# A change to a kernel

A Trainium2 kernel in raw Bass. Each change is traced through the code before it is run; then its result is given, and at the end why.

## The inputs

From the reference program:

~~~python
kernel_name = 'mk_audio_tower_d1_tok_audfeat256_c0a4a2'
~~~

The reference program's inputs, by name, type and shape:

~~~text
x: float32 [128, 1000, 16]
L0_tok_W: float32 [256, 256]
L0_tok_b: float32 [256]
L0_tok_gamma: float32 [256]
L0_tok_beta: float32 [256]
L0_attn_Wq: float32 [256, 256]
L0_attn_bq: float32 [256]
L0_attn_Wk: float32 [256, 256]
L0_attn_bk: float32 [256]
L0_attn_Wv: float32 [256, 256]
L0_attn_bv: float32 [256]
L0_attn_scale: float32 [1]
L0_ffn_router_w1: float32 [256, 128]
L0_ffn_router_b1: float32 [128]
L0_ffn_router_w2: float32 [128, 6]
L0_ffn_router_b2: float32 [6]
L0_ffn_expert_w1: float32 [6, 256, 256]
L0_ffn_expert_b1: float32 [6, 256]
L0_ffn_expert_w2: float32 [6, 256, 256]
L0_ffn_expert_b2: float32 [6, 256]
L0_ffn_expert_w3: float32 [6, 256, 256]
L0_ffn_expert_b3: float32 [6, 256]
~~~

## The kernel

This version passes the check below. Parts that the changes do not touch are left out, as marked.

~~~python
from contextlib import ExitStack
import numpy as np
import concourse.bass as bass
from concourse import mybir
F32 = mybir.dt.float32
F32R = mybir.dt.float32r
BF16 = mybir.dt.bfloat16
I32 = mybir.dt.int32
U32 = mybir.dt.uint32
ALU = mybir.AluOpType
ACT = mybir.ActivationFunctionType
AX_X = mybir.AxisListType.X
P = 128
BATCH, SEQ, FEAT = 128, 1000, 16
PATCH, STRIDE = 16, 8
TOK = (SEQ - PATCH) // STRIDE + 1
ROWS_X = SEQ * FEAT // P
D = 256
DC = D // P
NE, TOPK = 6, 2
E8 = 8
EPS = 1e-5
GB = 4
G = BATCH // GB
GT = GB * TOK
NTOK = BATCH * TOK
DEPTH = 5
RING = 3
TILE = 512
TB = TILE // P
REGION = NTOK + TILE
NT = (NTOK * TOPK + NE * (TILE - 1)) // TILE
REC = D + E8 + 1
SLOTS = 4
AHEAD = 2
NCHUNK = NE * 3 * DC
assert NCHUNK == G + DEPTH - 1
SMALL = 2 * DC + D + E8
LN1_N, AV_N, TOPK_N, POS_N = 25, 14, 25, 4
ADDED = 16 * TB
def wait(eng, sem, value):
    if value <= 0:
        return
    eng.wait_ge(sem, value)
def wait_apart(eng, sem, value, passed):
    eng.wait_ge(sem, value)
    eng.sem_inc(passed, 1)
def audio_tower(nc, x, tok_w, tok_b, tok_gamma, tok_beta, wq, bq, wk, bk, wv, bv, scale,
                rw1, rb1, rw2, rb2, eweights, esmall, out):
    with ExitStack() as ctx:
        def sb(name, shape, dt=F32):
            return ctx.enter_context(nc.sbuf_tensor(name, shape, dt))
        def sem(name):
            return ctx.enter_context(nc.semaphore(name))
        banks = [ctx.enter_context(nc.psum_tensor(f"bank{i}", [P, 512], F32)) for i in range(8)]
        rows_dram = nc.dram_tensor("expert_rows", [NE * REGION + TILE, REC], F32, kind="Internal").ap()
        split_dram = nc.dram_tensor("split_weights", [NCHUNK, P, 2 * D], F32, kind="Internal").ap()
        ident = sb("ident", [P, P])
        before = sb("before", [P, P], BF16)
# ... lines 60 to 72 left out
        pad_rows = sb("pad_rows", [P, TB, REC])
        h = sb("h", [P, RING, GB, D])
        rec = sb("rec", [P, RING, GB, REC])
# ... lines 76 to 90 left out
        place = sb("place", [P, RING, GB + 1, E8])
# ... lines 92 to 102 left out
        t_ge, t_prod = sb("t_ge", [1, NT, E8]), sb("t_prod", [1, NT, E8])
        t_row, t_exp, t_load = sb("t_row", [1, NT]), sb("t_exp", [1, NT]), sb("t_load", [1, NT])
        pad_at = sb("pad_at", [1, E8], I32)
        row_tab, exp_tab, load_tab = (sb(n, [1, NT], I32) for n in ("row_tab", "exp_tab", "load_tab"))
        t_seq, t_half, t_new = sb("t_seq", [1, NT]), sb("t_half", [1, NT + 1]), sb("t_new", [1, NT])
        add_tab = sb("add_tab", [1, NT], I32)
        w_sb = [sb(f"w_sb{i}", [P, 3, DC, 2, D], F32R) for i in range(SLOTS)]
        small = sb("small", [P, SLOTS, SMALL])
        xg = sb("xg", [P, SLOTS, TB, REC])
        with ExitStack() as part_a:
            def sba(name, shape, dt=F32):
                return part_a.enter_context(nc.sbuf_tensor(name, shape, dt))
# ... lines 115 to 137 left out
        gcol = sb("gcol", [P, 2, TB])
        S = {n: sem(n) for n in (
            "tok_loaded", "const_loaded", "pool_const", "dve_const", "invs", "proj_high", "proj_low", "bias_zero",
            "w_high", "w_low", "dummy_cleared", "xT_high", "xT_low", "xn1T_low", "tok_ps", "ln1", "rstd1", "rstd2", "rstd3", "xn1_ready", "xn1T_ps", "xn1T_sb",
            "qk_ps", "qk_sb", "v_ps", "v_ready", "scores_ps", "score_max", "probs_ready", "pT_ps", "pT_sb",
            "av_ps", "av", "xn2_ready", "xn2T_ps", "xn2T_sb", "rh_ps", "rh_sb", "logits_ps", "topk", "gate_exp",
            "pos_ps", "pos", "table", "pads_written", "routed",
            "txT_ps", "tx_act", "tx_lo", "h1_ps", "h1_v", "h1_split", "h2_ps", "h2_v", "h2_split",
            "tail_kept", "y_ps", "y_dve", "y_gated", "dve_passed", "pool_passed", "sp_passed", "first_loaded")}
        x_loaded = [sem(f"x_loaded{i}") for i in range(RING)]
        h2_stored = [sem(f"h2_stored{i}") for i in range(RING)]
        scattered = [sem(f"scattered{i}") for i in range(RING)]
        raw_loaded = [sem(f"raw_loaded{i}") for i in range(RING)]
        w_stored = [sem(f"w_stored{i}") for i in range(RING)]
        rows_loaded = [sem(f"rows_loaded{i}") for i in range(SLOTS)]
        w_loaded = [sem(f"w_loaded{i}") for i in range(SLOTS)]
        y_added = [sem(f"y_added{i}") for i in range(2)]
        N_TOK = 16 * 3
        N_CONST = 16 * 14
        def uses(slot):
            return (G - slot + RING - 1) // RING
        def pipeline(step):
            def straight(it):
                def group_of(s):
                    g = it - s
                    return (g, g % RING, g // RING) if 0 <= g < G else None
                step(it, group_of)
            for it in range(G + DEPTH - 1):
                straight(it)
        def slot_of(it, group_of):
            return it % RING, it // RING
        def bank_read(eng, *uses):
            for s, g, count in uses:
                if 0 <= g < G:
                    eng.wait_ge(s, count)
                    return
        def landed(t, slot, rnd):
            return (rnd * (SLOTS // 2) + slot // 2 + 1) * ADDED if t >= 0 else 0
        def tiles(step):
            for t in range(NT + 1):
                step(t, t % SLOTS, t // SLOTS)
        block = ctx.enter_context(nc.Block())
        @block.sync
        def _(sp):
            def const(dst, src):
                sp.dma_start(dst, src).then_inc(S["const_loaded"], 16)
            def load_x(g, slot):
                wait(sp, S["xT_low"], g - RING + 1)
                sp.dma_start(x_in[:, slot, :], x[:, bass.ds(g * (GB * ROWS_X), GB * ROWS_X)]
                             ).then_inc(x_loaded[slot], 16)
            def load_chunk(n, slot, rnd):
                wait(sp, S["w_low"], n - RING + 1)
                sp.dma_start(raw_w[:, slot, :], eweights[bass.ds(n, 1), :, :].rearrange("o p n -> (o p) n")
                             ).then_inc(raw_loaded[slot], 16)
# ... lines 192 to 200 left out
            const(rb2_bc[:], rb2.to_broadcast([P, NE]))
            const(rb1_col[:], rb1)
            load_chunk(0, 0, 0)
            sp.wait_ge(S["pool_const"], 8)
            sp.dma_start(out[NTOK:NTOK + TILE, :].rearrange("(p j) n -> p j n", p=P),
                         pad_rows[:, :, 0:D]).then_inc(S["dummy_cleared"], 16)
            sp.dma_start(rows_dram[NE * REGION:NE * REGION + TILE, :].rearrange("(p j) n -> p (j n)", p=P),
                         pad_rows[:].rearrange("p j n -> p (j n)")).then_inc(S["dummy_cleared"], 16)
            def step(it, group_of):
                slot_it, rnd_it = slot_of(it, group_of)
                if it + 1 < G:
                    load_x(it + 1, (slot_it + 1) % RING)
                if it + 1 < NCHUNK:
                    load_chunk(it + 1, (slot_it + 1) % RING, rnd_it)
                sp.wait_ge(S["w_low"], it + 1)
                sp.wait_ge(S["w_high"], it + 1)
                sp.dma_start(split_dram[bass.ds(it, 1), :, :].rearrange("o p n -> (o p) n"),
                             half_w[:, slot_it, :, :].rearrange("p b n -> p (b n)").bitcast(F32)
                             ).then_inc(w_stored[slot_it], 16)
                if G - 1 <= it < G - 1 + AHEAD:
                    slot = it - (G - 1)
                    for i in range(RING):
                        sp.wait_ge(w_stored[i], 16 * (3 * DC // RING))
                    sp.dma_start(w_sb[slot][:].rearrange("p a c b n -> p (a c) (b n)").bitcast(F32),
                                 split_dram[0:3 * DC, :, :].rearrange("q p n -> p q n")).then_inc(S["first_loaded"], 16)
                    sp.dma_start(small[:, slot, :], esmall[0, :, :]).then_inc(S["first_loaded"], 16)
                if group_of(2):
                    g, slot, rnd = group_of(2)
                    sp.wait_ge(S["av"], g * AV_N + 1 + GB)
                    sp.dma_start(out[bass.ds(g * GT, GT), :].rearrange("(b p) n -> p b n", p=TOK),
                                 h[0:TOK, slot, :, :]).then_inc(h2_stored[slot], 16)
            pipeline(step)
            sp.wait_ge(S["table"], 1)
            for e in range(NE):
                at = sp.value_load(pad_at[0:1, e:e + 1], min_val=0, max_val=NE * REGION)
                sp.dma_start(rows_dram[bass.ds(at, TILE), :].rearrange("(p j) n -> p (j n)", p=P),
                             pad_rows[:].rearrange("p j n -> p (j n)")).then_inc(S["pads_written"], 16)
            sp.wait_ge(S["table"], 14)
            for i in range(RING):
                sp.wait_ge(w_stored[i], 16 * (NCHUNK // RING))
            def expert_of(t):
                return (sp.value_load(exp_tab[0:1, bass.ds(t, 1)], min_val=0, max_val=NE - 1),
                        sp.value_load(load_tab[0:1, bass.ds(t, 1)], min_val=0, max_val=1))
            def load_weights(slot, expert, fresh):
                sp.dma_start(w_sb[slot][:].rearrange("p a c b n -> p (a c) (b n)").bitcast(F32),
                             split_dram[bass.ds(expert * (3 * DC), 3 * DC), :, :].rearrange("q p n -> p q n"),
                             cond=fresh != 0).then_inc(w_loaded[slot], 16)
                sp.dma_start(small[:, slot, :], esmall[bass.ds(expert, 1), :, :].rearrange("o p n -> (o p) n"),
                             cond=fresh != 0).then_inc(w_loaded[slot], 16)
            def row_of(t):
                return sp.value_load(row_tab[0:1, bass.ds(t, 1)], min_val=0, max_val=NE * REGION)
            def load_rows(slot, row):
                sp.dma_start(xg[:, slot, :, :].rearrange("p j n -> p (j n)"),
                             rows_dram[bass.ds(row, TILE), :].rearrange("(p j) n -> p (j n)", p=P)
                             ).then_inc(rows_loaded[slot], 16)
            sp.wait_ge(S["first_loaded"], 32 * AHEAD)
            load_weights(0, *expert_of(0))
            first_rows = [row_of(t) for t in range(SLOTS)]
            first_experts = [expert_of(t) for t in range(1, SLOTS)]
            for i in range(RING):
                sp.wait_ge(h2_stored[i], 16 * uses(i))
                sp.wait_ge(scattered[i], 16 * GB * TOPK * uses(i))
            sp.wait_ge(S["dummy_cleared"], 32)
            sp.wait_ge(S["pads_written"], 16 * NE)
            sp.sem_inc(S["routed"], 1)
            load_rows(0, first_rows[0])
            for t in range(1, SLOTS):
                load_rows(t, first_rows[t])
                load_weights(t, *first_experts[t - 1])
            def load_tile(t, slot, rnd):
                if t < SLOTS or t >= NT:
                    return
                wait_apart(sp, S["txT_ps"], (t - SLOTS + 1) * 2, S["sp_passed"])
                wait_apart(sp, S["tail_kept"], (t - SLOTS + 1) * 2, S["sp_passed"])
                load_rows(slot, row_of(t))
                wait_apart(sp, S["y_dve"], (t - SLOTS + 1) * 4, S["sp_passed"])
                load_weights(slot, *expert_of(t))
            tiles(load_tile)
            for i in range(2):
                sp.wait_ge(y_added[i], (NT - i + 1) // 2 * ADDED)
        @block.gpsimd
        def _(pool):
            done = S["pool_const"]
            pool.memset(ident[:], 0.0).then_inc(done, 1)
            pool.memset(before[:], 0.0).then_inc(done, 1)
            pool.memset(ones[:], 1.0).then_inc(done, 1)
            pool.memset(pad_rows[:], 0.0).then_inc(done, 1)
            pool.wait_ge(done, 4)
            pool.affine_select(out=ident[:], in_=ident[:], compare_op=ALU.not_equal, fill=1.0, base=0,
                               pattern=[[-1, P]], channel_multiplier=1).then_inc(done, 1)
            pool.affine_select(out=before[:], in_=before[:], compare_op=ALU.is_ge, fill=1.0, base=0,
                               pattern=[[-1, P]], channel_multiplier=1).then_inc(done, 1)
# ... lines 293 to 312 left out
            def inverse_std(which, ready, g):
                pool.tensor_scalar(vareps[0:TOK, which, :], mv[0:TOK, which, :, 1], EPS, None,
                                   ALU.add).then_inc(ready, 1)
                pool.wait_ge(ready, g * 2 + 1)
                pool.tensor_tensor(rstd[0:TOK, which, :], vareps[0:TOK, which, :], neghalf[0:TOK, :],
                                   ALU.pow).then_inc(ready, 1)
            def scatter(slot, pieces):
                for n in pieces:
                    j, k = divmod(n, TOPK)
                    pool.indirect_dma_start(
                        rows_dram, bass.IndirectOffsetOnAxis(ap=row_i[0:TOK, slot, j, k:k + 1], axis=0),
                        rec[0:TOK, slot, j, :], None).then_inc(scattered[slot], 16)
            def step(it, group_of):
                x0, x2, x4, x5 = (group_of(s) for s in (0, 2, 4, 5))
                if x0:
                    g, slot, rnd = x0
                    wait_apart(pool, S["ln1"], g * LN1_N + 2 * GB, S["pool_passed"])
                    inverse_std(0, S["rstd1"], g)
                if x5:
                    scatter(x5[1], range(3, 6))
                if x0:
                    g, slot, rnd = x0
                    wait(pool, S["xn1_ready"], g * GB)
                    wait_apart(pool, S["ln1"], g * LN1_N + 6 * GB, S["pool_passed"])
                    inverse_std(1, S["rstd2"], g)
                if x5:
                    scatter(x5[1], range(6, 8))
                if x2:
                    g, slot, rnd = x2
                    wait(pool, S["xn2_ready"], g * GB)
                    wait_apart(pool, S["av"], g * AV_N + 1 + 3 * GB, S["pool_passed"])
                    inverse_std(2, S["rstd3"], g)
                if x4:
                    g, slot, rnd = x4
                    pool.wait_ge(S["pos"], (g + 1) * POS_N)
                    pool.wait_ge(S["topk"], (g + 1) * TOPK_N)
                    wait_apart(pool, S["xn2_ready"], (g + 1) * GB, S["pool_passed"])
                    scatter(slot, range(3 if g < G - 1 else GB * TOPK))
            pipeline(step)
            pool.wait_ge(S["routed"], 1)
            pool.wait_ge(S["table"], 15)
            def add_tile(t, slot, rnd):
                if t == 0:
                    return
                s = (slot - 1) % SLOTS
                ys = (slot - 1) % 2
                if t in (2, 3):
                    pool.wait_ge(y_added[1 - ys], ADDED)
                elif t > 3:
                    at = pool.value_load(add_tab[0:1, bass.ds(t - 1, 1)], min_val=ADDED, max_val=NT * ADDED)
                    pool.wait_ge(y_added[1 - ys], at)
                wait_apart(pool, S["y_gated"], t * TB, S["pool_passed"])
                for j in range(TB):
                    pool.indirect_dma_start(
                        out, bass.IndirectOffsetOnAxis(ap=tail[:, s, j, E8:].bitcast(I32), axis=0),
                        yo[:, ys, j, :], None, compute_op=ALU.add).then_inc(y_added[ys], 16)
            tiles(add_tile)
        @block.tensor
        def _(pe):
            pe.wait_ge(S["pool_const"], 19)
            def product(bank, lhs, rhs, first, last):
                for n, (a, b) in enumerate(((0, 0), (0, 1), (1, 0))):
                    mm = pe.matmul(bank, lhs[a], rhs[b], start=(first and n == 0), stop=(last and n == 2))
                return mm
            def step(it, group_of):
# ... lines 378 to 445 left out
                if x4:
# ... lines 447 to 450 left out
                    W = GB * E8
# ... lines 452 to 512 left out
            def turn(t, slot, rnd):
                pe.wait_ge(rows_loaded[slot], rnd * 16 + 16)
                for c in range(DC):
                    wait(pe, S["tx_act"], t * 4 - 3 + c)
                    for j in range(TB):
                        mm = pe.transpose(banks[c][:, j * P:(j + 1) * P], xg[:, slot, j, c * P:(c + 1) * P], ident[:])
                    mm.then_inc(S["txT_ps"], 1)
            def layer(slot, n, bank, hi, lo, read, count, done):
                w = w_sb[slot]
                for m in range(DC):
                    wait(pe, read, count + m)
                    for c in range(DC):
                        for p, (wh, act) in enumerate(((0, hi), (0, lo), (1, hi))):
                            mm = pe.matmul(banks[bank + m][:], w[:, n, c, wh, m * P:(m + 1) * P], act[:, c, :],
                                           start=(c == 0 and p == 0), stop=(c == DC - 1 and p == 2))
                    mm.then_inc(done, 1)
            def tile_step(t, slot, rnd):
                if t < NT:
                    pe.wait_ge(w_loaded[slot], rnd * 32 + 32)
                    pe.wait_ge(S["tx_lo"], t * 2 + 2)
                    pe.wait_ge(S["tx_act"], t * 4 + 4)
                    layer(slot, 0, 2, x_hi, x_lo, S["h1_v"], t * 2 - 1, S["h1_ps"])
                if t + 1 < NT:
                    nxt = (slot + 1) % SLOTS
                    turn(t + 1, nxt, rnd + (slot + 1) // SLOTS)
                if t >= 1:
                    w = w_sb[(slot - 1) % SLOTS]
                    pe.wait_ge(S["h2_split"], t * 4)
                    for b in range(2):
                        wait(pe, S["y_dve"], (t - 1) * 4 - 1 + b)
                        for j in (2 * b, 2 * b + 1):
                            for c in range(DC):
                                for p, (act, wh) in enumerate(((h2_hi, 0), (h2_lo, 0), (h2_hi, 1))):
                                    mm = pe.matmul(banks[6 + b][:, (j % 2) * D:(j % 2 + 1) * D],
                                                   act[:, c, j * P:(j + 1) * P], w[:, 2, c, wh, :],
                                                   start=(c == 0 and p == 0), stop=(c == DC - 1 and p == 2))
                        mm.then_inc(S["y_ps"], 1)
                if t < NT:
                    pe.wait_ge(S["h1_split"], t * 4 + 4)
                    layer(slot, 1, 4, h1_hi, h1_lo, S["h2_v"], t * 2 - 1, S["h2_ps"])
            turn(0, 0, 0)
            tiles(tile_step)
        @block.scalar
        def _(act):
            def const(dst, src):
                act.dma_start(dst, src).then_inc(S["const_loaded"], 16)
# ... lines 559 to 565 left out
            def high_halves(n):
                act.activation(proj[n][:, 0, :, :], proj_raw[n][:], ACT.Identity).then_inc(S["proj_high"], 1)
            def high_bias(n):
                for r in (0, 32):
                    act.activation(bias_row[n][r:r + 1, :], bias_raw[n][r:r + 1, :], ACT.Identity
                                   ).then_inc(S["proj_high"], 1)
            act.wait_ge(S["tok_loaded"], N_TOK)
            act.wait_ge(S["pool_const"], 19)
            high_halves("tok")
            high_bias("tok")
            def step(it, group_of):
# ... lines 577 to 663 left out
                                       banks[6 + pair][0:TOK, :].rearrange("p (b n) -> p b n", b=2),
                                       ACT.Identity).then_inc(S["v_ready"], 1)
            pipeline(step)
            def read_rows(t):
                for c in range(DC):
                    act.wait_ge(S["txT_ps"], t * 2 + c + 1)
                    if c == 0:
                        wait(act, S["tx_lo"], t * 2)
                    act.activation(xv[:, c, :], banks[c][:], ACT.Identity).then_inc(S["tx_act"], 1)
                for c in range(DC):
                    act.wait_ge(S["tx_act"], t * 4 + 1 + c)
                    act.activation(x_hi[:, c, :], xv[:, c, :], ACT.Identity).then_inc(S["tx_act"], 1)
            def tile_step(t, slot, rnd):
                if t < NT:
                    for m in range(DC):
                        if m == 0:
                            act.wait_ge(w_loaded[slot], rnd * 32 + 32)
                        act.wait_ge(S["h1_ps"], t * 2 + m + 1)
                        wait(act, S["h1_split"], t * 4 - 2 + 2 * m)
                        act.activation(h1v[:, m, :], banks[2 + m][:], ACT.Relu,
# ... lines 684 to 701 left out
        def _(v):
            def low_halves(n, high):
                v.wait_ge(S["proj_high"], high)
                v.tensor_tensor(proj[n][:, 1, :, :], proj_raw[n][:], proj[n][:, 0, :, :].bitcast(F32),
                                ALU.subtract).then_inc(S["proj_low"], 1)
            def low_bias(n, high):
                v.wait_ge(S["proj_high"], high)
                v.tensor_tensor(bias_row[n][32:33, :], bias_raw[n][32:33, :], bias_row[n][32:33, :].bitcast(F32),
                                ALU.subtract).then_inc(S["proj_low"], 1)
            v.wait_ge(S["tok_loaded"], N_TOK)
            v.wait_ge(S["pool_const"], 19)
            low_halves("tok", 1)
            low_bias("tok", 3)
            R = slice(0, TOK)
            def embedded(j):
                return banks[6 + j // 2][R, (j % 2) * D:(j % 2 + 1) * D]
# ... lines 718 to 727 left out
            def step(it, group_of):
# ... lines 729 to 765 left out
                if x4:
# ... lines 767 to 771 left out
                    v.tensor_tensor(place[R, slot, :, :],
                                    banks[4][R, 0:(GB + 1) * E8].rearrange("p (b e) -> p b e", e=E8),
                                    carry.unsqueeze(1).to_broadcast([TOK, GB + 1, E8]), ALU.add).then_inc(S["pos"], 1)
                if x0:
                    g, slot, rnd = x0
                    at = g * LN1_N
                    v.wait_ge(S["rstd1"], g * 2 + 2)
                    for j in range(GB):
                        v.scalar_tensor_tensor(out=y[R, j, :], in0=embedded(j), scalar=mv[R, 0, j, 0:1],
# ... lines 781 to 798 left out
                    v.tensor_reduce(rowf[R, :, :], placed[R, :, :, :], AX_X, ALU.add).then_inc(S["pos"], 1)
                    v.wait_ge(S["pos"], at + 3)
                    wait(v, scattered[slot], rnd * (16 * GB * TOPK))
                    v.tensor_copy(row_i[R, slot, :, :], rowf[R, :, :]).then_inc(S["pos"], 1)
# ... lines 803 to 828 left out
            def group(col):
                return col.unsqueeze(2).to_broadcast([TOK, GB, E8])
# ... lines 831 to 885 left out
            def made(ins):
                ins.then_inc(s, 1)
                n[0] += 1
                v.wait_ge(s, n[0])
# ... lines 890 to 901 left out
            made(v.tensor_reduce(t_row[:], t_prod[:, :, 0:NE], AX_X, ALU.add))
            made(v.scalar_tensor_tensor(out=t_row[:], in0=t_iota[:], scalar=float(TILE), in1=t_row[:],
                                        op0=ALU.mult, op1=ALU.add))
            made(v.tensor_scalar(row_tab[:], t_row[:], float(NE * REGION), None, ALU.min))
            made(v.tensor_reduce(t_exp[:], t_ge[:, :, 0:NE - 1], AX_X, ALU.add))
            v.tensor_copy(exp_tab[:], t_exp[:])
            v.tensor_scalar(t_load[:, 0:AHEAD], t_exp[:, 0:AHEAD], 0.0, None, ALU.not_equal)
            v.memset(t_load[:, AHEAD:SLOTS], 1.0)
            v.tensor_tensor(t_load[:, SLOTS:NT], t_exp[:, SLOTS:NT], t_exp[:, 0:NT - SLOTS], ALU.not_equal
                            ).then_inc(S["dve_const"], 1)
            v.wait_ge(S["dve_const"], 1)
            v.tensor_copy(load_tab[:], t_load[:]).then_inc(s, 1)
            v.tensor_tensor(t_seq[:], t_exp[:], t_ge[:, :, NE - 1], ALU.add).then_inc(S["dve_const"], 1)
            v.wait_ge(S["dve_const"], 2)
            v.tensor_tensor(t_new[:, 1:NT], t_seq[:, 1:NT], t_seq[:, 0:NT - 1], ALU.not_equal
                            ).then_inc(S["dve_const"], 1)
            v.wait_ge(S["dve_const"], 3)
            v.tensor_tensor(t_new[:, 1:NT], t_new[:, 1:NT], t_ge[:, 1:NT, NE - 1], ALU.max).then_inc(S["dve_const"], 1)
            v.wait_ge(S["dve_const"], 4)
            v.scalar_tensor_tensor(out=t_new[:, 1:NT], in0=t_new[:, 1:NT], scalar=float(ADDED), in1=t_half[:, 1:NT],
                                   op0=ALU.mult, op1=ALU.add).then_inc(S["dve_const"], 1)
            v.wait_ge(S["dve_const"], 5)
            v.tensor_copy(add_tab[:, 1:NT], t_new[:, 1:NT]).then_inc(S["table"], 1)
            def split_low(lo, val, hi, ready):
                v.tensor_tensor(lo, val, hi.bitcast(F32), ALU.subtract).then_inc(ready, 1)
# ... lines 927 to 929 left out
                v.tensor_copy(tail[:, slot, :, 0:E8], xg[:, slot, :, D:D + E8]).then_inc(S["tail_kept"], 1)
# ... lines 931 to 941 left out
            def tile_step(t, slot, rnd):
# ... lines 943 to 946 left out
                if t >= 1:
                    p, ys = (slot - 1) % SLOTS, (slot - 1) % 2
                    at = (t - 1) * 4
                    wait(v, S["y_gated"], (t - 2) * TB)
                    wait(v, y_added[ys], landed(t - 3, (slot - 3) % SLOTS, rnd - (1 if slot < 3 else 0)))
                    v.wait_ge(w_loaded[p], (rnd - (1 if p == SLOTS - 1 else 0)) * 32 + 32)
                    v.tensor_tensor(gsel[:], tail[:, p, :, 0:E8],
                                    small[:, p, 2 * DC + D:SMALL].unsqueeze(1).to_broadcast([P, TB, E8]),
                                    ALU.mult).then_inc(S["y_dve"], 1)
                    v.wait_ge(S["y_dve"], at + 1)
                    v.tensor_reduce(gcol[:, ys, :], gsel[:], AX_X, ALU.add).then_inc(S["y_dve"], 1)
# ... lines 958 to 967 left out
def kernel(**inputs):
# ... lines 969 to 971 left out
    def columns(v):
        return np.moveaxis(v.reshape(*v.shape[:-1], DC, P), -1, -2)
    onehot = np.broadcast_to(np.eye(NE, E8, dtype=np.float32)[:, None, :], (NE, P, E8))
    small = np.concatenate([columns(a["L0_ffn_expert_b1"]), columns(a["L0_ffn_expert_b2"]),
                            np.broadcast_to(a["L0_ffn_expert_b3"][:, None, :], (NE, P, D)), onehot], axis=2)
# ... lines 977 to 990 left out
    for name, v in arrays.items():
        v = np.ascontiguousarray(v)
        feeds[f"in_{name}"] = v
        args.append(nc.dram_tensor(f"in_{name}", v.shape, mybir.dt.from_np(v.dtype), kind="ExternalInput").ap())
    out = nc.dram_tensor("out", [NTOK + TILE, D], F32, kind="ExternalOutput").ap()
    audio_tower(nc, *args, out)
    r = run(nc, [feeds], core_ids=[0])
    return r.results[0]["out"][:NTOK].reshape(BATCH, TOK, D)
~~~

## The check

Each version is built for the chip and then run in the instruction-level simulator with its race detector on. The run must end, and the outputs must be finite and agree with the reference within bounds. A version can fail by a data race, a semaphore race, a deadlock, NaN or inf, wrong values, a read of memory that it has not written, or a refusal by the build. The simulator fills memory that was never written with NaN and refuses most reads of bytes that still belong to an earlier tile.

## Change 1, to the kernel above

~~~diff
--- before.py
+++ after.py
@@ -32,12 +32,17 @@
 NT = (NTOK * TOPK + NE * (TILE - 1)) // TILE
 REC = D + E8 + 1
 SLOTS = 4
+WSLOTS = 2
 AHEAD = 2
 NCHUNK = NE * 3 * DC
 assert NCHUNK == G + DEPTH - 1
 SMALL = 2 * DC + D + E8
 LN1_N, AV_N, TOPK_N, POS_N = 25, 14, 25, 4
 ADDED = 16 * TB
+SPARE = NT - NTOK * TOPK // TILE
+LAST = 3
+ALL_SENT, ALL_PADS = 16 * LAST * GB * TOPK, 16 * NE
+ROWS_AT, EXPERTS_AT, ADDS_AT = 16, 18, 19
 def wait(eng, sem, value):
     if value <= 0:
         return
@@ -53,7 +58,7 @@
         def sem(name):
             return ctx.enter_context(nc.semaphore(name))
         banks = [ctx.enter_context(nc.psum_tensor(f"bank{i}", [P, 512], F32)) for i in range(8)]
-        rows_dram = nc.dram_tensor("expert_rows", [NE * REGION + TILE, REC], F32, kind="Internal").ap()
+        rows_dram = nc.dram_tensor("expert_rows", [NE * REGION + SPARE * TILE, REC], F32, kind="Internal").ap()
         split_dram = nc.dram_tensor("split_weights", [NCHUNK, P, 2 * D], F32, kind="Internal").ap()
         ident = sb("ident", [P, P])
         before = sb("before", [P, P], BF16)
@@ -104,9 +109,13 @@
         t_row, t_exp, t_load = sb("t_row", [1, NT]), sb("t_exp", [1, NT]), sb("t_load", [1, NT])
         pad_at = sb("pad_at", [1, E8], I32)
         row_tab, exp_tab, load_tab = (sb(n, [1, NT], I32) for n in ("row_tab", "exp_tab", "load_tab"))
+        t_wload, wload_tab = sb("t_wload", [1, NT]), sb("wload_tab", [1, NT], I32)
+        t_seen, t_more, t_room = sb("t_seen", [1, E8]), sb("t_more", [1, E8]), sb("t_room", [1, SLOTS, NE - 1])
+        t_left, t_need = sb("t_left", [1, SLOTS]), sb("t_need", [1, 2, SLOTS])
+        need_tab = sb("need_tab", [1, 2, SLOTS], I32)
         t_seq, t_half, t_new = sb("t_seq", [1, NT]), sb("t_half", [1, NT + 1]), sb("t_new", [1, NT])
         add_tab = sb("add_tab", [1, NT], I32)
-        w_sb = [sb(f"w_sb{i}", [P, 3, DC, 2, D], F32R) for i in range(SLOTS)]
+        w_sb = [sb(f"w_sb{i}", [P, 3, DC, 2, D], F32R) for i in range(WSLOTS)]
         small = sb("small", [P, SLOTS, SMALL])
         xg = sb("xg", [P, SLOTS, TB, REC])
         with ExitStack() as part_a:
@@ -141,7 +150,7 @@
             "w_high", "w_low", "dummy_cleared", "xT_high", "xT_low", "xn1T_low", "tok_ps", "ln1", "rstd1", "rstd2", "rstd3", "xn1_ready", "xn1T_ps", "xn1T_sb",
             "qk_ps", "qk_sb", "v_ps", "v_ready", "scores_ps", "score_max", "probs_ready", "pT_ps", "pT_sb",
             "av_ps", "av", "xn2_ready", "xn2T_ps", "xn2T_sb", "rh_ps", "rh_sb", "logits_ps", "topk", "gate_exp",
-            "pos_ps", "pos", "table", "pads_written", "routed",
+            "pos_ps", "pos", "table", "late_sent", "pads_written", "seen",
             "txT_ps", "tx_act", "tx_lo", "h1_ps", "h1_v", "h1_split", "h2_ps", "h2_v", "h2_split",
             "tail_kept", "y_ps", "y_dve", "y_gated", "dve_passed", "pool_passed", "sp_passed", "first_loaded")}
         x_loaded = [sem(f"x_loaded{i}") for i in range(RING)]
@@ -150,7 +159,8 @@
         raw_loaded = [sem(f"raw_loaded{i}") for i in range(RING)]
         w_stored = [sem(f"w_stored{i}") for i in range(RING)]
         rows_loaded = [sem(f"rows_loaded{i}") for i in range(SLOTS)]
-        w_loaded = [sem(f"w_loaded{i}") for i in range(SLOTS)]
+        w_loaded = [[sem(f"w{n + 1}_loaded{i}") for n in range(3)] for i in range(WSLOTS)]
+        small_loaded = [sem(f"small_loaded{i}") for i in range(SLOTS)]
         y_added = [sem(f"y_added{i}") for i in range(2)]
         N_TOK = 16 * 3
         N_CONST = 16 * 14
@@ -164,6 +174,12 @@
                 step(it, group_of)
             for it in range(G + DEPTH - 1):
                 straight(it)
+        def write_pads(eng, experts):
+            eng.wait_ge(S["table"], 1)
+            for e in experts:
+                at = eng.value_load(pad_at[0:1, e:e + 1], min_val=0, max_val=NE * REGION)
+                eng.dma_start(rows_dram[bass.ds(at, TILE), :].rearrange("(p j) n -> p (j n)", p=P),
+                              pad_rows[:].rearrange("p j n -> p (j n)")).then_inc(S["pads_written"], 16)
         def slot_of(it, group_of):
             return it % RING, it // RING
         def bank_read(eng, *uses):
@@ -171,6 +187,8 @@
                 if 0 <= g < G:
                     eng.wait_ge(s, count)
                     return
+        def fetched(slot, rnd):
+            return (rnd * (SLOTS // WSLOTS) + slot // WSLOTS + 1) * 16
         def landed(t, slot, rnd):
             return (rnd * (SLOTS // 2) + slot // 2 + 1) * ADDED if t >= 0 else 0
         def tiles(step):
@@ -201,13 +219,20 @@
             const(rb2_bc[:], rb2.to_broadcast([P, NE]))
             const(rb1_col[:], rb1)
             load_chunk(0, 0, 0)
-            sp.wait_ge(S["pool_const"], 8)
-            sp.dma_start(out[NTOK:NTOK + TILE, :].rearrange("(p j) n -> p j n", p=P),
-                         pad_rows[:, :, 0:D]).then_inc(S["dummy_cleared"], 16)
-            sp.dma_start(rows_dram[NE * REGION:NE * REGION + TILE, :].rearrange("(p j) n -> p (j n)", p=P),
-                         pad_rows[:].rearrange("p j n -> p (j n)")).then_inc(S["dummy_cleared"], 16)
+            def spare_rows():
+                for i in range(2):
+                    sp.dma_start(out[NTOK + i * TILE:NTOK + (i + 1) * TILE, :].rearrange("(p j) n -> p j n", p=P),
+                                 pad_rows[:, :, 0:D]).then_inc(S["dummy_cleared"], 16)
+                for i in range(SPARE):
+                    at = NE * REGION + i * TILE
+                    src = pad_rows[:] if i % 2 == 0 else xg[:, 0, :, :]
+                    sp.dma_start(rows_dram[at:at + TILE, :].rearrange("(p j) n -> p (j n)", p=P),
+                                 src.rearrange("p j n -> p (j n)")).then_inc(S["dummy_cleared"], 16)
+            sp.wait_ge(S["pool_const"], 19)
             def step(it, group_of):
                 slot_it, rnd_it = slot_of(it, group_of)
+                if it == DEPTH:
+                    spare_rows()
                 if it + 1 < G:
                     load_x(it + 1, (slot_it + 1) % RING)
                 if it + 1 < NCHUNK:
@@ -230,52 +255,72 @@
                     sp.dma_start(out[bass.ds(g * GT, GT), :].rearrange("(b p) n -> p b n", p=TOK),
                                  h[0:TOK, slot, :, :]).then_inc(h2_stored[slot], 16)
             pipeline(step)
-            sp.wait_ge(S["table"], 1)
-            for e in range(NE):
-                at = sp.value_load(pad_at[0:1, e:e + 1], min_val=0, max_val=NE * REGION)
-                sp.dma_start(rows_dram[bass.ds(at, TILE), :].rearrange("(p j) n -> p (j n)", p=P),
-                             pad_rows[:].rearrange("p j n -> p (j n)")).then_inc(S["pads_written"], 16)
-            sp.wait_ge(S["table"], 14)
-            for i in range(RING):
-                sp.wait_ge(w_stored[i], 16 * (NCHUNK // RING))
+            write_pads(sp, range(NE // 2))
             def expert_of(t):
-                return (sp.value_load(exp_tab[0:1, bass.ds(t, 1)], min_val=0, max_val=NE - 1),
-                        sp.value_load(load_tab[0:1, bass.ds(t, 1)], min_val=0, max_val=1))
-            def load_weights(slot, expert, fresh):
-                sp.dma_start(w_sb[slot][:].rearrange("p a c b n -> p (a c) (b n)").bitcast(F32),
-                             split_dram[bass.ds(expert * (3 * DC), 3 * DC), :, :].rearrange("q p n -> p q n"),
-                             cond=fresh != 0).then_inc(w_loaded[slot], 16)
-                sp.dma_start(small[:, slot, :], esmall[bass.ds(expert, 1), :, :].rearrange("o p n -> (o p) n"),
-                             cond=fresh != 0).then_inc(w_loaded[slot], 16)
+                return sp.value_load(exp_tab[0:1, bass.ds(t, 1)], min_val=0, max_val=NE - 1)
+            def load_layers(t, layers):
+                expert = expert_of(t)
+                fresh = sp.value_load(wload_tab[0:1, bass.ds(t, 1)], min_val=0, max_val=1)
+                for n in layers:
+                    sp.dma_start(w_sb[t % WSLOTS][:, n, :, :, :].rearrange("p c b n -> p c (b n)").bitcast(F32),
+                                 split_dram[bass.ds(expert * (3 * DC) + n * DC, DC), :, :].rearrange("q p n -> p q n"),
+                                 cond=fresh != 0).then_inc(w_loaded[t % WSLOTS][n], 16)
+            def load_small(t):
+                expert = expert_of(t)
+                fresh = sp.value_load(load_tab[0:1, bass.ds(t, 1)], min_val=0, max_val=1)
+                sp.dma_start(small[:, t % SLOTS, :], esmall[bass.ds(expert, 1), :, :].rearrange("o p n -> (o p) n"),
+                             cond=fresh != 0).then_inc(small_loaded[t % SLOTS], 16)
             def row_of(t):
-                return sp.value_load(row_tab[0:1, bass.ds(t, 1)], min_val=0, max_val=NE * REGION)
+                return sp.value_load(row_tab[0:1, bass.ds(t, 1)], min_val=0, max_val=NE * REGION + (SPARE - 1) * TILE)
             def load_rows(slot, row):
                 sp.dma_start(xg[:, slot, :, :].rearrange("p j n -> p (j n)"),
                              rows_dram[bass.ds(row, TILE), :].rearrange("(p j) n -> p (j n)", p=P)
                              ).then_inc(rows_loaded[slot], 16)
+            def first_tile_rows(t):
+                row = row_of(t)
+                for i, (of, every) in enumerate(((S["late_sent"], ALL_SENT), (S["pads_written"], ALL_PADS))):
+                    need = sp.value_load(need_tab[0:1, i, t:t + 1], min_val=16, max_val=every)
+                    wait_apart(sp, of, need, S["sp_passed"])
+                load_rows(t, row)
+            for i in range(RING):
+                sp.wait_ge(scattered[i], 16 * GB * TOPK * len(range(i, G - LAST, RING)))
+            sp.wait_ge(S["dummy_cleared"], 16 * (2 + SPARE))
+            sp.wait_ge(S["table"], ROWS_AT)
+            first_tile_rows(0)
+            sp.wait_ge(S["table"], EXPERTS_AT)
             sp.wait_ge(S["first_loaded"], 32 * AHEAD)
-            load_weights(0, *expert_of(0))
-            first_rows = [row_of(t) for t in range(SLOTS)]
-            first_experts = [expert_of(t) for t in range(1, SLOTS)]
             for i in range(RING):
-                sp.wait_ge(h2_stored[i], 16 * uses(i))
-                sp.wait_ge(scattered[i], 16 * GB * TOPK * uses(i))
-            sp.wait_ge(S["dummy_cleared"], 32)
-            sp.wait_ge(S["pads_written"], 16 * NE)
-            sp.sem_inc(S["routed"], 1)
-            load_rows(0, first_rows[0])
-            for t in range(1, SLOTS):
-                load_rows(t, first_rows[t])
-                load_weights(t, *first_experts[t - 1])
-            def load_tile(t, slot, rnd):
-                if t < SLOTS or t >= NT:
-                    return
-                wait_apart(sp, S["txT_ps"], (t - SLOTS + 1) * 2, S["sp_passed"])
-                wait_apart(sp, S["tail_kept"], (t - SLOTS + 1) * 2, S["sp_passed"])
-                load_rows(slot, row_of(t))
-                wait_apart(sp, S["y_dve"], (t - SLOTS + 1) * 4, S["sp_passed"])
-                load_weights(slot, *expert_of(t))
-            tiles(load_tile)
+                sp.wait_ge(w_stored[i], 16 * (NCHUNK // RING))
+            load_small(0)
+            load_layers(0, range(3))
+            first_tile_rows(1)
+            load_small(1)
+            load_layers(1, range(3))
+            for t in range(2, SLOTS):
+                first_tile_rows(t)
+                load_small(t)
+            sp.wait_ge(S["late_sent"], ALL_SENT)
+            sp.wait_ge(S["pads_written"], ALL_PADS)
+            def next_rows(t):
+                if t < NT:
+                    wait_apart(sp, S["txT_ps"], (t - SLOTS + 1) * 2, S["sp_passed"])
+                    wait_apart(sp, S["tail_kept"], (t - SLOTS + 1) * 2, S["sp_passed"])
+                    load_rows(t % SLOTS, row_of(t))
+            next_rows(SLOTS)
+            for t in range(NT):
+                if t + WSLOTS < NT:
+                    wait_apart(sp, S["h1_ps"], (t + 1) * 2, S["sp_passed"])
+                    load_layers(t + WSLOTS, (0,))
+                next_rows(t + SLOTS + 1)
+                if 1 <= t < NT - 1:
+                    wait_apart(sp, S["y_ps"], t * 2, S["sp_passed"])
+                    load_layers(t + 1, (2,))
+                if 1 <= t < NT - SLOTS + 1:
+                    wait_apart(sp, S["y_dve"], t * 4, S["sp_passed"])
+                    load_small(t + SLOTS - 1)
+                if t + WSLOTS < NT:
+                    wait_apart(sp, S["h2_ps"], (t + 1) * 2, S["sp_passed"])
+                    load_layers(t + WSLOTS, (1,))
             for i in range(2):
                 sp.wait_ge(y_added[i], (NT - i + 1) // 2 * ADDED)
         @block.gpsimd
@@ -285,7 +330,10 @@
             pool.memset(before[:], 0.0).then_inc(done, 1)
             pool.memset(ones[:], 1.0).then_inc(done, 1)
             pool.memset(pad_rows[:], 0.0).then_inc(done, 1)
-            pool.wait_ge(done, 4)
+            pool.memset(xg[:, 0, :, :], 0.0).then_inc(done, 1)
+            pool.wait_ge(done, 5)
+            pool.iota(xg[:, 0, :, D + E8:REC].bitcast(I32).rearrange("p j o -> p (j o)"), [[1, TB]], base=NTOK + TILE,
+                      channel_multiplier=TB).then_inc(done, 1)
             pool.affine_select(out=ident[:], in_=ident[:], compare_op=ALU.not_equal, fill=1.0, base=0,
                                pattern=[[-1, P]], channel_multiplier=1).then_inc(done, 1)
             pool.affine_select(out=before[:], in_=before[:], compare_op=ALU.is_ge, fill=1.0, base=0,
@@ -316,12 +364,13 @@
                 pool.wait_ge(ready, g * 2 + 1)
                 pool.tensor_tensor(rstd[0:TOK, which, :], vareps[0:TOK, which, :], neghalf[0:TOK, :],
                                    ALU.pow).then_inc(ready, 1)
-            def scatter(slot, pieces):
+            def scatter(g, slot, pieces):
+                sent = scattered[slot] if g < G - LAST else S["late_sent"]
                 for n in pieces:
                     j, k = divmod(n, TOPK)
                     pool.indirect_dma_start(
                         rows_dram, bass.IndirectOffsetOnAxis(ap=row_i[0:TOK, slot, j, k:k + 1], axis=0),
-                        rec[0:TOK, slot, j, :], None).then_inc(scattered[slot], 16)
+                        rec[0:TOK, slot, j, :], None).then_inc(sent, 16)
             def step(it, group_of):
                 x0, x2, x4, x5 = (group_of(s) for s in (0, 2, 4, 5))
                 if x0:
@@ -329,14 +378,14 @@
                     wait_apart(pool, S["ln1"], g * LN1_N + 2 * GB, S["pool_passed"])
                     inverse_std(0, S["rstd1"], g)
                 if x5:
-                    scatter(x5[1], range(3, 6))
+                    scatter(x5[0], x5[1], range(3, 6))
                 if x0:
                     g, slot, rnd = x0
                     wait(pool, S["xn1_ready"], g * GB)
                     wait_apart(pool, S["ln1"], g * LN1_N + 6 * GB, S["pool_passed"])
                     inverse_std(1, S["rstd2"], g)
                 if x5:
-                    scatter(x5[1], range(6, 8))
+                    scatter(x5[0], x5[1], range(6, 8))
                 if x2:
                     g, slot, rnd = x2
                     wait(pool, S["xn2_ready"], g * GB)
@@ -347,10 +396,12 @@
                     pool.wait_ge(S["pos"], (g + 1) * POS_N)
                     pool.wait_ge(S["topk"], (g + 1) * TOPK_N)
                     wait_apart(pool, S["xn2_ready"], (g + 1) * GB, S["pool_passed"])
-                    scatter(slot, range(3 if g < G - 1 else GB * TOPK))
+                    scatter(g, slot, range(3 if g < G - 1 else GB * TOPK))
             pipeline(step)
-            pool.wait_ge(S["routed"], 1)
-            pool.wait_ge(S["table"], 15)
+            for i in range(RING):
+                pool.wait_ge(h2_stored[i], 16 * uses(i))
+            pool.wait_ge(S["dummy_cleared"], 16 * (2 + SPARE))
+            pool.wait_ge(S["table"], ADDS_AT)
             def add_tile(t, slot, rnd):
                 if t == 0:
                     return
@@ -369,7 +420,7 @@
             tiles(add_tile)
         @block.tensor
         def _(pe):
-            pe.wait_ge(S["pool_const"], 19)
+            pe.wait_ge(S["pool_const"], 21)
             def product(bank, lhs, rhs, first, last):
                 for n, (a, b) in enumerate(((0, 0), (0, 1), (1, 0))):
                     mm = pe.matmul(bank, lhs[a], rhs[b], start=(first and n == 0), stop=(last and n == 2))
@@ -518,7 +569,7 @@
                         mm = pe.transpose(banks[c][:, j * P:(j + 1) * P], xg[:, slot, j, c * P:(c + 1) * P], ident[:])
                     mm.then_inc(S["txT_ps"], 1)
             def layer(slot, n, bank, hi, lo, read, count, done):
-                w = w_sb[slot]
+                w = w_sb[slot % WSLOTS]
                 for m in range(DC):
                     wait(pe, read, count + m)
                     for c in range(DC):
@@ -528,7 +579,7 @@
                     mm.then_inc(done, 1)
             def tile_step(t, slot, rnd):
                 if t < NT:
-                    pe.wait_ge(w_loaded[slot], rnd * 32 + 32)
+                    pe.wait_ge(w_loaded[slot % WSLOTS][0], fetched(slot, rnd))
                     pe.wait_ge(S["tx_lo"], t * 2 + 2)
                     pe.wait_ge(S["tx_act"], t * 4 + 4)
                     layer(slot, 0, 2, x_hi, x_lo, S["h1_v"], t * 2 - 1, S["h1_ps"])
@@ -536,7 +587,9 @@
                     nxt = (slot + 1) % SLOTS
                     turn(t + 1, nxt, rnd + (slot + 1) // SLOTS)
                 if t >= 1:
-                    w = w_sb[(slot - 1) % SLOTS]
+                    w = w_sb[(slot - 1) % WSLOTS]
+                    pe.wait_ge(w_loaded[(slot - 1) % WSLOTS][2],
+                               fetched((slot - 1) % SLOTS, rnd - (1 if slot == 0 else 0)))
                     pe.wait_ge(S["h2_split"], t * 4)
                     for b in range(2):
                         wait(pe, S["y_dve"], (t - 1) * 4 - 1 + b)
@@ -548,6 +601,7 @@
                                                    start=(c == 0 and p == 0), stop=(c == DC - 1 and p == 2))
                         mm.then_inc(S["y_ps"], 1)
                 if t < NT:
+                    pe.wait_ge(w_loaded[slot % WSLOTS][1], fetched(slot, rnd))
                     pe.wait_ge(S["h1_split"], t * 4 + 4)
                     layer(slot, 1, 4, h1_hi, h1_lo, S["h2_v"], t * 2 - 1, S["h2_ps"])
             turn(0, 0, 0)
@@ -570,7 +624,7 @@
                     act.activation(bias_row[n][r:r + 1, :], bias_raw[n][r:r + 1, :], ACT.Identity
                                    ).then_inc(S["proj_high"], 1)
             act.wait_ge(S["tok_loaded"], N_TOK)
-            act.wait_ge(S["pool_const"], 19)
+            act.wait_ge(S["pool_const"], 21)
             high_halves("tok")
             high_bias("tok")
             def step(it, group_of):
@@ -664,6 +718,7 @@
                                        banks[6 + pair][0:TOK, :].rearrange("p (b n) -> p b n", b=2),
                                        ACT.Identity).then_inc(S["v_ready"], 1)
             pipeline(step)
+            write_pads(act, range(NE // 2, NE))
             def read_rows(t):
                 for c in range(DC):
                     act.wait_ge(S["txT_ps"], t * 2 + c + 1)
@@ -677,7 +732,7 @@
                 if t < NT:
                     for m in range(DC):
                         if m == 0:
-                            act.wait_ge(w_loaded[slot], rnd * 32 + 32)
+                            act.wait_ge(small_loaded[slot], rnd * 16 + 16)
                         act.wait_ge(S["h1_ps"], t * 2 + m + 1)
                         wait(act, S["h1_split"], t * 4 - 2 + 2 * m)
                         act.activation(h1v[:, m, :], banks[2 + m][:], ACT.Relu,
@@ -709,7 +764,7 @@
                 v.tensor_tensor(bias_row[n][32:33, :], bias_raw[n][32:33, :], bias_row[n][32:33, :].bitcast(F32),
                                 ALU.subtract).then_inc(S["proj_low"], 1)
             v.wait_ge(S["tok_loaded"], N_TOK)
-            v.wait_ge(S["pool_const"], 19)
+            v.wait_ge(S["pool_const"], 21)
             low_halves("tok", 1)
             low_bias("tok", 3)
             R = slice(0, TOK)
@@ -772,6 +827,12 @@
                     v.tensor_tensor(place[R, slot, :, :],
                                     banks[4][R, 0:(GB + 1) * E8].rearrange("p (b e) -> p b e", e=E8),
                                     carry.unsqueeze(1).to_broadcast([TOK, GB + 1, E8]), ALU.add).then_inc(S["pos"], 1)
+                if x4 and x4[0] == G - LAST - 1:
+                    seen = place[0:1, x4[1], GB, :]
+                    v.wait_ge(S["pos"], x4[0] * POS_N + 1)
+                    v.tensor_copy(t_seen[:], seen)
+                    v.tensor_tensor(t_more[:, 0:NE - 1], seen[:, 1:NE], seen[:, 0:NE - 1], ALU.subtract
+                                    ).then_inc(S["seen"], 1)
                 if x0:
                     g, slot, rnd = x0
                     at = g * LN1_N
@@ -902,7 +963,16 @@
             made(v.tensor_reduce(t_row[:], t_prod[:, :, 0:NE], AX_X, ALU.add))
             made(v.scalar_tensor_tensor(out=t_row[:], in0=t_iota[:], scalar=float(TILE), in1=t_row[:],
                                         op0=ALU.mult, op1=ALU.add))
-            made(v.tensor_scalar(row_tab[:], t_row[:], float(NE * REGION), None, ALU.min))
+            v.tensor_copy(row_tab[:], t_row[:])
+            v.wait_ge(S["seen"], 1)
+            made(v.tensor_tensor(t_room[:], t_ge[:, 0:SLOTS, 0:NE - 1],
+                                 t_more[:, 0:NE - 1].unsqueeze(1).to_broadcast([1, SLOTS, NE - 1]), ALU.mult))
+            made(v.tensor_reduce(t_left[:], t_room[:], AX_X, ALU.add))
+            made(v.scalar_tensor_tensor(out=t_left[:], in0=t_left[:], scalar=t_seen[:, 0:1], in1=t_row[:, 0:SLOTS],
+                                        op0=ALU.add, op1=ALU.subtract))
+            v.tensor_scalar(t_need[:, 1, :], t_left[:], float(TILE), float(ALL_PADS - 16), ALU.is_lt, ALU.mult)
+            made(v.tensor_scalar(t_need[:, 0, :], t_left[:], float(TILE), float(ALL_SENT - 16), ALU.is_lt, ALU.mult))
+            made(v.tensor_scalar(need_tab[:], t_need[:], 16.0, None, ALU.add))
             made(v.tensor_reduce(t_exp[:], t_ge[:, :, 0:NE - 1], AX_X, ALU.add))
             v.tensor_copy(exp_tab[:], t_exp[:])
             v.tensor_scalar(t_load[:, 0:AHEAD], t_exp[:, 0:AHEAD], 0.0, None, ALU.not_equal)
@@ -910,13 +980,16 @@
             v.tensor_tensor(t_load[:, SLOTS:NT], t_exp[:, SLOTS:NT], t_exp[:, 0:NT - SLOTS], ALU.not_equal
                             ).then_inc(S["dve_const"], 1)
             v.wait_ge(S["dve_const"], 1)
-            v.tensor_copy(load_tab[:], t_load[:]).then_inc(s, 1)
+            v.tensor_copy(load_tab[:], t_load[:])
+            v.tensor_scalar(t_wload[:, 0:WSLOTS], t_exp[:, 0:WSLOTS], 0.0, None, ALU.not_equal)
+            v.tensor_tensor(t_wload[:, WSLOTS:NT], t_exp[:, WSLOTS:NT], t_exp[:, 0:NT - WSLOTS], ALU.not_equal
+                            ).then_inc(S["dve_const"], 1)
+            v.wait_ge(S["dve_const"], 2)
+            v.tensor_copy(wload_tab[:], t_wload[:]).then_inc(s, 1)
             v.tensor_tensor(t_seq[:], t_exp[:], t_ge[:, :, NE - 1], ALU.add).then_inc(S["dve_const"], 1)
-            v.wait_ge(S["dve_const"], 2)
+            v.wait_ge(S["dve_const"], 3)
             v.tensor_tensor(t_new[:, 1:NT], t_seq[:, 1:NT], t_seq[:, 0:NT - 1], ALU.not_equal
                             ).then_inc(S["dve_const"], 1)
-            v.wait_ge(S["dve_const"], 3)
-            v.tensor_tensor(t_new[:, 1:NT], t_new[:, 1:NT], t_ge[:, 1:NT, NE - 1], ALU.max).then_inc(S["dve_const"], 1)
             v.wait_ge(S["dve_const"], 4)
             v.scalar_tensor_tensor(out=t_new[:, 1:NT], in0=t_new[:, 1:NT], scalar=float(ADDED), in1=t_half[:, 1:NT],
                                    op0=ALU.mult, op1=ALU.add).then_inc(S["dve_const"], 1)
@@ -949,7 +1022,7 @@
                     at = (t - 1) * 4
                     wait(v, S["y_gated"], (t - 2) * TB)
                     wait(v, y_added[ys], landed(t - 3, (slot - 3) % SLOTS, rnd - (1 if slot < 3 else 0)))
-                    v.wait_ge(w_loaded[p], (rnd - (1 if p == SLOTS - 1 else 0)) * 32 + 32)
+                    v.wait_ge(small_loaded[p], (rnd - (1 if p == SLOTS - 1 else 0)) * 16 + 16)
                     v.tensor_tensor(gsel[:], tail[:, p, :, 0:E8],
                                     small[:, p, 2 * DC + D:SMALL].unsqueeze(1).to_broadcast([P, TB, E8]),
                                     ALU.mult).then_inc(S["y_dve"], 1)
@@ -992,7 +1065,7 @@
         v = np.ascontiguousarray(v)
         feeds[f"in_{name}"] = v
         args.append(nc.dram_tensor(f"in_{name}", v.shape, mybir.dt.from_np(v.dtype), kind="ExternalInput").ap())
-    out = nc.dram_tensor("out", [NTOK + TILE, D], F32, kind="ExternalOutput").ap()
+    out = nc.dram_tensor("out", [NTOK + 2 * TILE, D], F32, kind="ExternalOutput").ap()
     audio_tower(nc, *args, out)
     r = run(nc, [feeds], core_ids=[0])
     return r.results[0]["out"][:NTOK].reshape(BATCH, TOK, D)
~~~

### Trace

1. The hunks, in order.
- Constants: WSLOTS=2, SPARE, LAST=3, ALL_SENT, ALL_PADS, ROWS_AT/EXPERTS_AT/ADDS_AT.
- `rows_dram` gets SPARE spare tiles. New `wload_tab`, `need_tab`, `t_seen`, `t_more`, `t_room`, `t_left`, `t_need`. `w_sb` goes from 4 slots to 2.
- Semaphores: `routed` goes; `late_sent`, `seen`, per-layer `w_loaded` and `small_loaded` come.
- `write_pads` is shared by SP and ACT. `spare_rows` runs at it==5.
- The SP tail is rewritten: per-layer loads and early first tiles.
- Pool: memset and iota on `xg` slot 0, constants 19 to 21, late scatters on `late_sent`, new waits before the adds.
- PE, ACT and DVE: new load waits. DVE: a snapshot of `place`, `row_tab` without the clamp, new table counts, `t_new` without the max.
- `out` has two dummy tiles.

2. Sizes. TOK=124, NTOK=15872, NTOK*TOPK/512=62, NT=34810//512=67, SPARE=5. REGION=16384. `w_sb` loses 2*12288*4/2 = 24576 bytes per partition (one slot is 3*2*2*256*4=12288 bytes), and the new rows are small. SBUF usage shrinks.

3. Table counts. In the old code `load_tab` was 14, so `t_exp` was 13, the clamped `row_tab` 12 and the multiply-add for `t_row` 11. Now: `t_room` 12, `t_left` 13, second `t_left` 14, `t_need` row 0 15, `need_tab` 16, `t_exp` 17, `wload_tab` 18, `add_tab` 19. The constants 16/18/19 match. `row_tab` has no increment of its own, but five later DVE increments precede SP's read. `dve_const`: t_load 1, t_wload 2, t_seq 3, t_new 4, the multiply-add 5; each wait matches.

4. Spare tile rows. Does removing the clamp go out of bounds? The definition of `t_prod` is left out. If it moves each passed expert to its region end, tile t past the total lands at NE*REGION+(t-total)*512. The total is at least 62, so the offset is at most 4*512, which is the declared `max_val` and the last of five tiles written. All five are filled before any read by `sp.wait_ge(S["dummy_cleared"], 16 * (2 + SPARE))`, 112 = 7 DMAs.

5. `xg[:, 0]` as a DMA source. Pool memset is the fifth `done`, `pool.wait_ge(done, 5)` orders the iota, and SP's wait at 19 covers count 6. The overwrite by `load_rows(0)` follows `dummy_cleared`. Intermediate Pool waits in the left-out constant lines cannot be checked against the two extra increments.

6. Adds. With the max gone, may two neighbouring spare tiles add into one dummy row? Spare i uses ids from NTOK when even and NTOK+512 when odd, so neighbours differ. Spare 0 follows the last expert, where `t_seq` goes from 5 to 6 and the full wait stays. Tiles two apart are ordered by DVE's `wait(v, y_added[ys], landed(t - 3, ...))`, which precedes the `y_gated` that Pool awaits. Closed. The removed `routed` wait also covered h2_stored and dummy_cleared; Pool now waits both itself.

7. Weights. Tile t uses slot t%2 and waits (t//2+1)*16, which is `fetched`: t=0 gives 16, t=5 (slot 1, rnd 1) gives 48, t=66 (slot 2, rnd 16) gives 544. Layer 0 of t+2 is issued after `h1_ps` (t+1)*2; layer 2 of t+1 after `y_ps` t*2, the end of tile t-1; layer 1 of t+2 after `h2_ps` (t+1)*2. Each overwrites what PE has finished, and PE waited for the previous load on that semaphore. The last layer 2 load is t=65 for tile 66. `t_wload` compares with t-2 and the first two with expert 0, which `first_loaded` put in slots 0 and 1.

8. `small`: the load for t+3 follows `y_dve` t*4, the end of tile t-1, which has the same slot. t=1 loads tile 4, t=63 loads tile 66. Slots 2 and 3 are forced by the memset of 1.0.

9. Deadlock? At SP iteration t, `next_rows(t+5)` waits for the turn and tail of tile t+1. PE step t needs layer 2 of t-1 and layer 1 of t, both issued by iteration t-2 or initially, and tile t+1's rows came earlier. Even if DVE keeps that tail in step t+1, layer 0 and layer 1 of t+1 and layer 2 of t came in iteration t-1. No cycle. Early on, ACT waits `table` 1 before its pads; DVE's table waits on `seen`, its own increment at group 28.

10. Early reads. SP waits `scattered[i]` for groups 0..28: 10, 10 and 9 groups. Groups 29..31 use `late_sent`, 3*8*16=384. DVE's reuse waits for those are 9, 10 and 10 rounds on `scattered`, still reachable. `t_left` telescopes to seen[expert] minus the tile's row. At 512 or more the tile is full of rows already landed; otherwise both totals are awaited. The read of `place` follows `pos` at 28*4+1, taking the printed first increment as the group's first. The base of `carry` is left out; a region base fits. Late scatters and pads write other rows than a full tile. The old code also wrote pads while scatters could be in flight, so address-disjoint traffic in this tensor already occurs.

11. Semaphore ambiguity. With a full tile, need is 16 on `late_sent` and on `pads_written`. The latter is raised by SP and ACT DMAs at once, so any of them can supply the 16. The Trainium skill's DMA page warns that in-flight DMAs sharing a semaphore fill one another's counts. Does any data depend on that 16? No: a full tile needs neither, and `sp.wait_ge(S["late_sent"], ALL_SENT)` and the pads total follow before tile 4. Functionally harmless, but a strict semaphore checker could object. This remains open.

12. Part A memory. `load_rows(0)` is now issued before SP's last `w_stored` waits, so the question is whether ACT can write `xv` while the last split-weight store still reads `half_w`. Whether those two share bytes is in left-out allocations. `h`, `rec` and `pad_rows`, other late DMA sources, are printed as permanent buffers. No fault can be shown.

13. Weighing. No count, bound or dependency in the printed lines fails. The riskiest new access is the early `load_rows` in `first_tile_rows`, closed by the `scattered` waits for groups 0..28 together with `need_tab`. The main residual risk is the ambiguous wait at 16, then the aliasing of step 12. The forecast is a pass, with a semaphore race as the chief alternative.

Verdict before the run: it passes the check (chance of passing: 59 in 100).

### Result

The version failed with a semaphore race.

~~~text
SemaphoreRace: SP (I-449) waits for semaphore $144 late_sent >= 16, which can be met by Pool (I-12511) (incremented it to 16) and also by Pool (I-12588) (incremented it to 384): on hardware the wait may pass after either.
~~~

## Trying a fix

Step 11 left this open: at `late_sent` >= 16 any of Pool's 24 unordered late scatters can supply the count, I-12511 or I-12588; `pads_written` has the same slip. The increment that reaches 16 must be fixed: the first DMA of each has to land before the others issue.

~~~diff
--- before.py
+++ after.py
@@ -178,4 +178,6 @@
             eng.wait_ge(S["table"], 1)
             for e in experts:
+                if e in (1, NE // 2):
+                    eng.wait_ge(S["pads_written"], 16)
                 at = eng.value_load(pad_at[0:1, e:e + 1], min_val=0, max_val=NE * REGION)
                 eng.dma_start(rows_dram[bass.ds(at, TILE), :].rearrange("(p j) n -> p (j n)", p=P),
@@ -372,4 +374,6 @@
                         rows_dram, bass.IndirectOffsetOnAxis(ap=row_i[0:TOK, slot, j, k:k + 1], axis=0),
                         rec[0:TOK, slot, j, :], None).then_inc(sent, 16)
+                    if g == G - LAST and n == 0:
+                        pool.wait_ge(S["late_sent"], 16)
             def step(it, group_of):
                 x0, x2, x4, x5 = (group_of(s) for s in (0, 2, 4, 5))
~~~

Group 29's first scatter and expert 0's pad now land before any other increment of their semaphores is issued, so every uncounted increment follows the counted one. Totals stay 384 and 96. SP's first pad does not depend on what ACT does after its pipeline, so the new waits add no cycle. Left are left-out Pool counts and the aliasing of step 12, which the first fault may have hidden; a pass is more likely than not. Chance of passing: 77 in 100.

The patched version passed the check.

The run confirms that the two waits clear the race; the patched version was not run on a chip. The fault is cured: the increment that makes 16 is now fixed. Given up is the overlap of group 29's first scatter with the scatters behind it, and of expert 0's pad with the other pads; early first tiles and per-layer loads stay. The `pads_written` hunk was not tested alone, so its need is not proven. The try's sentence that the first DMA "has to land before the others issue" is stricter than the rule, which also allows an uncounted increment that is ordered after the wait.

## Why change 1 failed

For a wait for at least a count, an increment that it did not count but that could stand in for one it counted must be ordered after the wait or after the increments it counted; here the later scatters are ordered after neither SP's wait nor the first scatter. Before the change SP awaited only totals here, `16 * GB * TOPK * uses(i)` on each `scattered[i]` and `16 * NE` on the pads. On a chip too the wait may pass after either scatter. By step 10's reading, which rests on the left-out lines of `t_ge` and `carry`, the small value is chosen only when the tile needs no late row and no pad. On that reading the patch guards no data: it makes the order that the check asks for.

The trace in hindsight. Step 11 reached the place: "With a full tile, need is 16 on `late_sent` and on `pads_written`". It then asked whether data depends on that 16, and called the wait "Functionally harmless". That answers the chip question, but the check also fails a version for a semaphore race. It also pinned the multiple producers on `pads_written`, raised by SP and ACT, though Pool's scatters alone suffice. Comparing the 384 of step 10 with a wait of 16, with no printed completion wait between the scatters, showed it before the run.

Step 13 is false in consequence: "No count, bound or dependency in the printed lines fails".

Step 2 also has a false product, without effect on the result: "2*12288*4/2 = 24576" gives 49152. The saving of 24576 bytes is right, as two slots of 12288 bytes each.

The `pads_written` wait at 16 has the same form, but the message does not report it.

To carry over. When a change lets a runtime value choose between a trivial wait and a full one on a semaphore raised by many in-flight DMAs, check that every increment that the trivial value does not count is ordered after the wait or after the increments that it does count. A wait that guards no data can still be a semaphore race to the check.
